# A change to a kernel

A Trainium2 kernel in raw Bass. Each change is traced through the code before it is run; then its result is given, and at the end why.

## The inputs

From the reference program:

~~~python
kernel_name = 'mk_gps_d1_gnn_r32_b9fa19'
~~~

The reference program's inputs, by name, type and shape:

~~~text
x: float32 [3125, 256]
src: int32 [50000]
dst: int32 [50000]
L0_gnn_W: float32 [256, 256]
L0_gnn_att_src: float32 [8, 32]
L0_gnn_att_dst: float32 [8, 32]
L0_gnn_bias: float32 [256]
L0_gnn_W_res: float32 [256, 256]
L0_gnn_ln1_g: float32 [256]
L0_gnn_ln1_b: float32 [256]
L0_gnn_ln2_g: float32 [256]
L0_gnn_ln2_b: float32 [256]
L0_gnn_ffn_w1: float32 [256, 1024]
L0_gnn_ffn_b1: float32 [1024]
L0_gnn_ffn_w2: float32 [1024, 256]
L0_gnn_ffn_b2: float32 [256]
L0_mix_t: float32 [4]
L0_mix_w_qkv: float32 [256, 384]
L0_mix_mem_kv: float32 [2, 4, 32, 4]
L0_mix_w_out: float32 [128, 256]
L0_mix_b_out: float32 [256]
L0_mix_g_out: float32 [256]
L0_mix_g_pre: float32 [256]
L0_ffn_Wr: float32 [256, 8]
L0_ffn_br: float32 [8]
L0_ffn_ln_g: float32 [8, 256]
L0_ffn_ln_b: float32 [8, 256]
L0_ffn_W1: float32 [8, 256, 1024]
L0_ffn_b1: float32 [8, 1024]
L0_ffn_W2: float32 [8, 1024, 256]
L0_ffn_b2: float32 [8, 256]
~~~

## The kernel

This version passes the check below. Parts that the changes do not touch are left out, as marked.

~~~python
from contextlib import ExitStack
import concourse.bass as bass
from concourse import mybir
P = 128
F32 = mybir.dt.float32
BF16 = mybir.dt.bfloat16
I32 = mybir.dt.int32
ALU = mybir.AluOpType
ACT = mybir.ActivationFunctionType
AX_X = mybir.AxisListType.X
RMAX = bass.bass_isa.ReduceOp.max
N = 3125
E = 50000
D = 256
KT = D // P
TILES = -(-N // P)
NP = TILES * P
FULL = N // P
REST = N - FULL * P
GH, GHD = 8, 32
MH, MHD, MEM = 4, 32, 4
MC = MH * MHD
# ... lines 23 to 26 left out
JG = 4
EG = JG * P
GROUPS = -(-E // EG)
GFULL = E // EG
GREST = E - GFULL * EG
ITEMS = GROUPS + TILES - 1
RING = 3
GRING = 4
# ... lines 35 to 40 left out
LAST, OWN, NEXT = range(3)
NEED_BITS, NEED_PER = ITEMS.bit_length(), GRING
NEED = -(-GROUPS // NEED_PER) * NEED_PER
BACK, FIELDS = 2, 4
BLOCK_BITS = (TILES - 1).bit_length()
WORDS = ITEMS + 2
# ... lines 47 to 52 stand in the diff
    def __init__(self, w1h, w1l, w2h, w2l):
        self.w1h, self.w1l, self.w2h, self.w2l = w1h, w1l, w2h, w2l
class Chain:
    def __init__(self, eng, sem, n=0):
        self.eng, self.sem, self.n = eng, sem, n
# ... lines 58 to 61 left out
def by_pairs(eng, lo, hi, body):
    pairs = (hi - lo) // 2
    if pairs:
        with eng.Fori(0, pairs) as m:
            body(m * 2 + lo, lo % 2)
            body(m * 2 + (lo + 1), (lo + 1) % 2)
    if (hi - lo) % 2:
        body(hi - 1, (hi - 1) % 2)
# ... lines 70 to 73 left out
def field(nc, eng, word, at, top):
    return within(nc, eng, (word >> at) & ((1 << top.bit_length()) - 1), top)
# ... lines 76 to 80 left out
def after(eng, sem, n):
    if not (isinstance(n, int) and n <= 0):
        eng.wait_ge(sem, n)
def row_on_all(v):
    return v.rearrange("(a d) -> a d", a=1).to_broadcast([P, v.shape[0]])
def setup_and_nodes(nc, k, a):
    with ExitStack() as own, nc.Block() as block:
        def sb(name, shape, dt=F32):
            return own.enter_context(nc.sbuf_tensor(name, shape, dt))
        def ps(name, shape):
            return own.enter_context(nc.psum_tensor(name, shape, F32))
        def sem(name):
            return own.enter_context(nc.semaphore(name))
# ... lines 94 to 96 left out
        gbias = sb("gbias", [P, D])
        att = sb("att", [P, 2, D])
        g1c = sb("g1c", [P, 3, KT])
# ... lines 100 to 105 stand in the diff
        start_b = sb("start_b", [P, 1])
        cnt_sb = sb("cnt_sb", [P, TILES + 1])
        step_b = sb("step_b", [P, P])
        mask_g = sb("mask_g", [P, 1])
        need_f = sb("need_f", [1, NEED])
        need_i = sb("need_i", [1, NEED], I32)
        weight = sb("weight", [P, FIELDS])
# ... lines 113 to 121 left out
        an = sb("an", [P, 2, D])
# ... lines 123 to 133 left out
        kexp_t = sb("kexp_t", [P, 2, P])
# ... lines 135 to 138 left out
        qmax = sb("qmax", [P, TILES * MH])
        qsum = sb("qsum", [P, TILES * MH])
        ps_a = [ps(f"ps_a{i}", [P, KT, P]) for i in range(2)]
# ... lines 142 to 147 stand in the diff
            sem(n) for n in ("s_edge_f", "s_edge_t", "s_edge_out", "s_below", "s_cnt", "s_steps", "s_items"))
        s_dve, s_scale, s_an, s_bn, s_ta, s_tb, s_at, s_bt, s_hr, s_qkv, s_hr_out, s_qkv_out = (
            sem(n) for n in ("s_dve", "s_scale", "s_an", "s_bn", "s_ta", "s_tb", "s_at", "s_bt", "s_hr", "s_qkv",
                             "s_hr_out", "s_qkv_out"))
        s_nodes, s_gmax, s_gall, s_zself, s_wself, s_kmax, s_kexp, s_kt, s_kt_out, s_ctx = (
            sem(n) for n in ("s_nodes", "s_gmax", "s_gall", "s_zself", "s_wself", "s_kmax", "s_kexp", "s_kt",
                             "s_kt_out", "s_ctx"))
        s_var, s_root = sem("s_var"), sem("s_root")
        s_ctx_n, s_ctx_t, s_ctx_to, s_cw, s_q0, s_q1, s_act = (
# ... lines 157 to 170 stand in the diff
            sp.dma_start(wout[:], a.m_wout).then_inc(s_w, 16)
            for n, v in enumerate((a.ln1_g, a.ln1_b, a.m_gpre)):
                sp.dma_start(g1c[:, n, :], cols(v)).then_inc(s_row, 16)
# ... lines 174 to 179 left out
            sp.dma_start(k.rows_in.rearrange("(t p) d -> p t d", p=P),
                         zero_row[:].unsqueeze(1).to_broadcast([P, MOE_STEPS * WIDE, D])).then_inc(s_zeroed, 16)
            sp.wait_ge(s_edge_f, 1)
            sp.dma_start(k.dst_f, edge_f[0:GROUPS, 1, :]).then_inc(s_dstf, 16)
            sp.wait_ge(s_qkv_out, TILES)
            sp.dma_start(keys[:, N:N + MEM], a.m_mem[0].rearrange("h d m -> (h d) m")).then_inc(s_memkv, 16)
            sp.dma_start(vals[REST:REST + MEM, FULL, 0:MC], a.m_mem[1].rearrange("h d m -> m (h d)")).then_inc(s_memkv, 16)
            sp.wait_ge(s_nodes, 1)
# ... lines 188 to 192 left out
        def _(pool):
            nc.gpsimd.memset(edge_i[:, 0, :], 0).then_inc(s_clear, 1)
            nc.gpsimd.memset(edge_i[:, 1, :], NP + P).then_inc(s_clear, 1)
            nc.gpsimd.memset(k.acc[:, FULL, :], 0.0).then_inc(s_clear, 1)
            nc.gpsimd.iota(k.pidx[:], pattern=[[0, 1]], base=0, channel_multiplier=1,
                           allow_small_or_imprecise_dtypes=True).then_inc(s_iota, 1)
            nc.gpsimd.iota(k.iota_n[:], pattern=[[1, NP]], base=0, channel_multiplier=0,
                           allow_small_or_imprecise_dtypes=True).then_inc(s_iota, 1)
            nc.gpsimd.iota(k.node_id[:], pattern=[[P, TILES]], base=0, channel_multiplier=1,
                           allow_small_or_imprecise_dtypes=True).then_inc(s_iota, 1)
            nc.gpsimd.iota(edge0[:], pattern=[[EG, GROUPS]], base=0, channel_multiplier=0,
                           allow_small_or_imprecise_dtypes=True).then_inc(s_iota, 1)
            nc.gpsimd.iota(mask_g[:], pattern=[[0, 1]], base=0, channel_multiplier=EG,
                           allow_small_or_imprecise_dtypes=True).then_inc(s_iota, 1)
            nc.gpsimd.memset(vals[:, :, MC:MC + 1], 1.0).then_inc(s_iota, 1)
            nc.gpsimd.memset(need_f[:], 0.0).then_inc(s_iota, 1)
            nc.gpsimd.memset(zero_row[:], 0.0).then_inc(s_iota, 1)
            pool.wait_ge(s_gmax, 1)
            nc.gpsimd.partition_all_reduce(gmax[:, 1, :], gmax[:, 0, :], P, RMAX).then_inc(s_gall, 1)
# ... lines 212 to 218 stand in the diff
            link(nc.vector.tensor_tensor(st_b[:], stats[:, :, 2], stats[:, :, 5], ALU.add))
            link(nc.vector.scalar_tensor_tensor(out=st_v[:], in0=st_a[:], scalar=D / 4.0, in1=st_b[:], op0=ALU.mult,
# ... lines 221 to 225 left out
            link(nc.vector.reciprocal(st_a[:], rstd[:]))
# ... lines 227 to 229 left out
            link(nc.vector.reciprocal(rstd[:], st_b[:]))
            link(nc.vector.tensor_scalar(rstd[:], rstd[:], 2.0, None, ALU.mult))
        @block.vector
        def _(dve):
            link = Chain(dve, s_dve)
            link(nc.vector.memset(k.ones[:], 1.0))
            link(nc.vector.memset(head_mask[:], 0.0))
            for h in range(MH):
# ... lines 238 to 279 stand in the diff
                                        ALU.subtract, ALU.mult)
            by_pairs(dve, 0, TILES - 1, norm0)
            link(nc.vector.tensor_scalar(k.xn0[:, TILES - 1, :], k.acc[:, TILES - 1, :], mean[:, TILES - 1:TILES],
# ... lines 283 to 285 left out
            nc.vector.scalar_tensor_tensor(out=rms[:], in0=st_b[:], scalar=float(D), in1=st_v[:], op0=ALU.mult,
                                           op1=ALU.add).then_inc(s_var, 1)
            dve.wait_ge(s_root, 3)
# ... lines 289 to 300 stand in the diff
                    m = nc.vector.tensor_scalar(an_t[:, par, kt, :], ps_a[par][:, kt, :], g1c[:, 0, kt:kt + 1],
                                                g1c[:, 1, kt:kt + 1], ALU.mult, ALU.add)
# ... lines 303 to 332 stand in the diff
            link(nc.vector.scalar_tensor_tensor(out=k.node_am[:, :, GH:2 * GH], in0=zself[:], scalar=SLOPE,
                                                in1=zself[:], op0=ALU.mult, op1=ALU.max))
# ... lines 335 to 339 left out
            link(nc.vector.tensor_reduce(kmax[:, 0:1], keys[:, 0:N + MEM], AX_X, ALU.max))
            nc.vector.tensor_scalar(kmax[:, 1:2], kmax[:, 0:1], -1.0, None, ALU.mult).then_inc(s_kmax, 1)
            qv = k.q[:].rearrange("p t (h d) -> p (t h) d", h=MH)
# ... lines 343 to 355 stand in the diff
                hv = k.agg[:, t0:t1, 0:D].rearrange("p t (h d) -> p t h d", h=GH)
# ... lines 357 to 362 stand in the diff
                                           op0=ALU.mult, op1=ALU.mult).then_inc(s_ctx_n, 1)
            dve.wait_ge(s_ctx_t, 1)
# ... lines 365 to 374 stand in the diff
                act.wait_ge(s_var, n + 1)
                nc.scalar.activation(v[:], v[:], ACT.Sqrt).then_inc(s_root, 1)
            act.wait_ge(s_scale, 1)
            act.wait_ge(s_row, 16 * 11)
# ... lines 379 to 385 stand in the diff
                    m = nc.scalar.activation(bn_t[:, par, kt, :], ps_b[par][:, kt, :], ACT.Copy, scale=g1c[:, 2, kt:kt + 1])
# ... lines 387 to 439 stand in the diff
            def turn(i, par):
                pe.wait_ge(s_an, i + 1)
                after(pe, s_at, i - 1)
                for kt in range(KT):
                    m = nc.tensor.transpose(ps_a[par][:, kt, :], an[:, par, kt * P:(kt + 1) * P], k.ident[:])
                m.then_inc(s_ta, 1)
                pe.wait_ge(s_bn, i + 1)
                after(pe, s_bt, i - 1)
                for kt in range(KT):
                    m = nc.tensor.transpose(ps_b[par][:, kt, :], bn[:, par, kt * P:(kt + 1) * P], k.ident[:])
                m.then_inc(s_tb, 1)
            def products(i, par):
                pe.wait_ge(s_at, i + 1)
                after(pe, s_hr_out, i - 1)
                for kt in range(KT):
                    m = nc.tensor.matmul(ps_hr[par][:], an_t[:, par, kt, :], w_hr[:, kt, :], start=(kt == 0),
                                         stop=(kt == KT - 1))
                m.then_inc(s_hr, 1)
                pe.wait_ge(s_bt, i + 1)
                after(pe, s_qkv_out, i - 1)
# ... lines 460 to 469 left out
            def node(i, par):
                turn(i + 1, 1 - par)
                products(i, par)
            turn(0, 0)
            node(0, 0)
# ... lines 475 to 480 stand in the diff
            def key_turn(i, par):
                pe.wait_ge(s_kexp, i + 1)
                after(pe, s_kt_out, i - 1)
                nc.tensor.transpose(ps_a[par][:, 0, :], kexp[:, par, :], k.ident[:]).then_inc(s_kt, 1)
            def context(i, par, first=False, last=False):
                pe.wait_ge(s_kt_out, i + 1)
                nc.tensor.matmul(ps_hr[0][:, 0:MC + 1], kexp_t[:, par, :], vals[:, i, :], start=first,
                                 stop=last).then_inc(s_ctx, 1)
# ... lines 489 to 491 left out
            def both(i, par):
                key_turn(i + 1, 1 - par)
                context(i, par)
            by_pairs(pe, 1, TILES - 1, both)
            context(TILES - 1, (TILES - 1) % 2, last=True)
            pe.wait_ge(s_ctx_n, 1)
            nc.tensor.transpose(ps_a[0][:, 0, :], ctx_n[:], k.ident[:]).then_inc(s_ctx_t, 1)
            pe.wait_ge(s_ctx_to, 1)
            nc.tensor.matmul(ps_hr[1][:, 0:D], ctx_t[:], wout[:], start=True, stop=True).then_inc(s_cw, 1)
def graph_items(nc, k, a):
    with ExitStack() as own, nc.Block() as block:
        def sb(name, shape, dt=F32):
            return own.enter_context(nc.sbuf_tensor(name, shape, dt))
        def sem(name):
            return own.enter_context(nc.semaphore(name))
        rows = sb("rows", [P, GRING, JG, ROW])
        index = sb("index", [P, GRING, JG], I32)
        dst_all = sb("dst_all", [P, GRING, EG])
        sel = sb("sel", [P, RING, JG, P])
        sel_t = sb("sel_t", [P, RING, EG])
        wx = sb("wx", [P, RING, JG, ROW])
        z = sb("z", [P, RING, 4, JG, GH])
        ps_am = [own.enter_context(nc.psum_tensor(f"ps_am{i}", [P, JG, 2 * GH], F32)) for i in range(RING)]
        ps_sum = [own.enter_context(nc.psum_tensor(f"ps_sum{i}", [P, ROW], F32)) for i in range(RING)]
        s_row = [sem(f"s_row{i}") for i in range(GRING)]
        s_dst = [sem(f"s_dst{i}") for i in range(GRING)]
# ... lines 518 to 521 left out
        def groups(eng, name, issue, landed):
            def turn(m, slots):
                for slot in range(slots):
                    n = slot % NEED_PER
                    if n == 0:
                        word = eng.value_load(k.need[0:1, bass.ds(m * (GRING // NEED_PER) + slot // NEED_PER, 1)], min_val=0,
                                              max_val=(1 << NEED_BITS * NEED_PER) - 1)
                    eng.wait_ge(s_wx, (word >> (NEED_BITS * n)) & ((1 << NEED_BITS) - 1))
                    eng.sem_inc(s_turn[name], 1)
                    issue(m * GRING + slot, slot)
                    landed((slot - 1) % GRING, m - (slot == 0))
            for slot in range(GRING):
# ... lines 534 to 536 left out
            with eng.Fori(0, GROUPS // GRING - 1) as m:
                turn(m + 1, GRING)
            turn(GROUPS // GRING, GROUPS % GRING)
            landed((GROUPS - 1) % GRING, (GROUPS - 1) // GRING)
        @block.gpsimd
        def _(pool):
            def gather(g, slot):
                nc.gpsimd.tensor_copy(index[:, slot, :], k.src_i[:, :, g]).then_inc(s_index, 1)
                pool.wait_ge(s_index, g + 1)
                pool.sem_inc(s_turn["index"], 1)
                for j in range(JG):
                    nc.gpsimd.indirect_dma_start(rows[:, slot, j, :], None, k.table, bass.IndirectOffsetOnAxis(
# ... lines 549 to 551 left out
        def _(sp):
            def spread(g, slot):
                sp.dma_start(dst_all[:, slot, :], k.dst_f[bass.ds(g, 1), :].to_broadcast([P, EG])).then_inc(s_dst[slot], 16)
            def landed(slot, turn):
                sp.wait_ge(s_dst[slot], (turn + 1) * 16)
                sp.sem_inc(s_dst_in, 1)
                sp.wait_ge(s_row[slot], (turn + 1) * (16 * JG))
                sp.sem_inc(s_rows_in, 1)
            groups(sp, "sp", spread, landed)
        def blocks(eng, i, lo):
            words, found = {}, {}
            def block(n):
                at = (n - lo) // FIELDS
                if at not in words:
                    words[at] = eng.value_load(k.items[0:1, bass.ds(i + (lo + at * FIELDS + BACK + 1), 1)], min_val=0,
                                               max_val=(1 << BLOCK_BITS * FIELDS) - 1)
                if n not in found:
                    found[n] = field(nc, eng, words[at], BLOCK_BITS * ((n - lo) % FIELDS), TILES - 1)
                return found[n]
            return block
        def group(eng, i, b):
            return within(nc, eng, (i - b) & ((1 << GROUPS.bit_length()) - 1), GROUPS - 1)
        @block.vector
        def _(dve):
            def select_t(i, s, g, slot, b):
                dve.wait_ge(s_dst_in, g + 1)
                after(dve, s_am, i - 2)
                nc.vector.tensor_scalar(sel_t[:, s, :], dst_all[:, slot, :], k.node_id[:, bass.ds(b, 1)], None,
                                        ALU.is_equal).then_inc(s_sel_t, 1)
            def weigh(i, s, slot):
                dve.wait_ge(s_w, i + 1)
                nc.vector.tensor_tensor(
                    wx[:, s, :, 0:D].rearrange("p j (h d) -> p j h d", h=GH),
                    rows[:, slot, :, 0:D].rearrange("p j (h d) -> p j h d", h=GH),
                    wx[:, s, :, D:ROW].unsqueeze(3).to_broadcast([P, JG, GH, GHD]), ALU.mult).then_inc(s_wx, 1)
            def add(i, s, b):
                dve.wait_ge(s_sum, i + 1)
                after(dve, s_add, i)
                nc.vector.tensor_tensor(k.agg[:, b, :], k.agg[:, b, :], ps_sum[s][:], ALU.add).then_inc(s_add, 1)
            def step(i, s, b, back=BACK, ahead=True):
# ... lines 592 to 595 left out
                nc.vector.tensor_tensor(zz[:, 0], rows[:, g & (GRING - 1), :, D:ROW], ps_am[s][:, :, 0:GH],
# ... lines 597 to 604 left out
                if back:
                    weigh(i - 1, (s - 1) % RING, group(dve, i - 1, b(-1)) & (GRING - 1))
                if back == BACK:
                    add(i - 2, (s - 2) % RING, b(-2))
                if ahead:
                    g = group(dve, i + 2, b(2))
                    select_t(i + 2, (s + 2) % RING, g, g & (GRING - 1), b(2))
# ... lines 612 to 618 left out
            select_t(1, 1, g, g & (GRING - 1), b(1))
# ... lines 620 to 624 left out
            for n in range(BACK):
                step(end + n, n, lambda at: b(n + at), ahead=False)
            weigh(end + 1, 1, group(dve, end + 1, b(1)) & (GRING - 1))
# ... lines 628 to 630 left out
        def _(act):
            def select(i, s, g, b):
                after(act, s_sum, i - 2)
                for j in range(JG):
                    m = nc.scalar.activation(sel[:, s, j, :], k.iota_n[:, bass.ds(b * P, P)], ACT.Abs, scale=-1.0,
                                             bias=k.dst_e[:, j, bass.ds(g, 1)])
                m.then_inc(s_abs, 1)
                act.wait_ge(s_abs, i + 1)
                nc.scalar.activation(sel[:, s], sel[:, s], ACT.Relu, scale=-1.0, bias=k.ones[:, 0:1]).then_inc(s_sel, 1)
            def weights(i, s):
                act.wait_ge(s_z, i + 1)
                nc.scalar.activation(wx[:, s, :, D:ROW], z[:, s, 3], ACT.Exp).then_inc(s_w, 1)
# ... lines 643 to 658 left out
        def _(pe):
            def shares(i, s, b):
                pe.wait_ge(s_sel_t, i + 1)
                after(pe, s_z, i - 2)
                for j in range(JG):
# ... lines 664 to 666 left out
            def sums(i, s):
                pe.wait_ge(s_wx, i + 1)
                pe.wait_ge(s_sel, i + 1)
                after(pe, s_add, i - 2)
                for j in range(JG):
                    m = nc.tensor.matmul(ps_sum[s][:], sel[:, s, j, :], wx[:, s, j, :], start=(j == 0), stop=(j == JG - 1))
# ... lines 673 to 689 left out
def feed_forward(nc, sb, ps, sem, n, width, name, gelu, weights, b1, xin, s_xin, gain, words=None):
# ... lines 691 to 700 left out
    s_turned, s_gained, s_xhi, s_x, s_up, s_gelu, s_hhi, s_h = (
        sem(name + v) for v in ("_turned", "_gained", "_xhi", "_x", "_up", "_gelu", "_hhi", "_h"))
    f.s_down, f.s_y, f.s_turned = sem(name + "_down"), sem(name + "_y"), s_turned
    def word(eng, i):
        return None if words is None else words(eng, i)
    def turn(pe, i, par):
        pe.wait_ge(s_xin, i + 1)
        after(pe, s_x, i)
        for kt in range(KT):
            for w in range(width):
                m = nc.tensor.transpose(ps_x[:, kt, w * P:(w + 1) * P], xin[:, par, w, kt * P:(kt + 1) * P], f.ident)
        m.then_inc(s_turned, 1)
    def up(pe, i, par, w):
        pe.wait_ge(s_x, i + 1)
        for q in range(2):
            after(pe, s_gelu, i * 2 + (q - 1))
# ... lines 717 to 723 left out
    def down(pe, i, par, w):
        after(pe, f.s_y, i - 1)
# ... lines 726 to 748 left out
    def act_program(act):
        def step(i, par):
            bias = b1(act, word(act, i))
            for q in range(2):
# ... lines 753 to 760 left out
                nc.scalar.copy(hh[:, par, q * half:(q + 1) * half], hf[:, q]).then_inc(s_hhi, 1)
# ... lines 762 to 764 left out
    def split_x(dve, i, par, w, which=NEXT):
# ... lines 766 to 777 left out
        nc.vector.tensor_tensor(xl[:, par], from_[:], xh[:, par], ALU.subtract).then_inc(s_x, 1)
# ... lines 779 to 784 left out
        def step(i, par, ahead=True):
# ... lines 786 to 808 left out
def row_sums(nc, dve, link, t, src):
    if src is not None:
        def one(i, _):
# ... lines 812 to 817 left out
    link(nc.vector.scalar_tensor_tensor(out=t.sq[:], in0=t.a[:], scalar=D / 4.0, in1=t.b[:], op0=ALU.mult, op1=ALU.add))
# ... lines 819 to 841 left out
def nodes_finish(nc, k, a):
    with ExitStack() as own, nc.Block() as block:
        def sb(name, shape, dt=F32):
            return own.enter_context(nc.sbuf_tensor(name, shape, dt))
        def ps(name, shape):
            return own.enter_context(nc.psum_tensor(name, shape, F32))
        def sem(name):
            return own.enter_context(nc.semaphore(name))
# ... lines 850 to 864 left out
        f.ident = k.ident[:]
# ... lines 866 to 873 left out
        def _(pool):
            nc.gpsimd.tensor_tensor(k.acc[:], k.acc[:], k.xn0[:], ALU.add).then_inc(s_base, 1)
# ... lines 876 to 879 left out
        def _(pe):
            def turn(i, par):
                pe.wait_ge(s_qcopy, i + 1)
                after(pe, s_qt_out, i - 1)
                nc.tensor.transpose(f.ps_y[par][:, 0, 0:P], qs[:, par, 0, 0:P], k.ident[:]).then_inc(s_qt, 1)
            def mix(i, par):
# ... lines 886 to 889 left out
                nc.tensor.matmul(out, k.ones[0:1, :], k.bout[0:1, :], start=False, stop=True).then_inc(s_mix, 1)
# ... lines 891 to 902 left out
        def _(act):
            def step(i, par):
                after(act, s_qt, i - 1)
                nc.scalar.copy(qs[:, par, 0, 0:P], k.q[:, i, :]).then_inc(s_qcopy, 1)
            def out(i, par):
                act.wait_ge(s_qt, i + 1)
                after(act, s_mix, i - 1)
                nc.scalar.copy(qt[:, par, :], f.ps_y[par][:, 0, 0:P]).then_inc(s_qt_out, 1)
            def mixed(i, par):
# ... lines 912 to 915 left out
                nc.scalar.activation(squares[:, par, :], rows, ACT.Square, accum_out=norm[:, bass.ds(i, 1)]).then_inc(s_mix_out, 1)
# ... lines 917 to 930 left out
            nc.scalar.copy(w.w1h[:], raw1[:].rearrange("p k (m b) -> p k b m", b=HB)).then_inc(s_whi, 1)
            nc.scalar.copy(w.w2h[:], raw2[:]).then_inc(s_whi, 1)
# ... lines 933 to 940 left out
        def _(dve):
# ... lines 942 to 965 left out
            base = link.n
            def before(i, par):
# ... lines 968 to 975 left out
                nc.vector.tensor_tensor(k.acc[:, i, :], k.acc[:, i, :], xin[:, par, 0, :], ALU.add).then_inc(s_acc, 1)
            def leave(i, par, *_):
                dve.wait_ge(f.s_down, i + 1)
                dve.wait_ge(s_acc, i + 1)
                nc.vector.tensor_tensor(k.acc[:, i, :], k.acc[:, i, :], f.ps_y[par][:, 0, :], ALU.add).then_inc(f.s_y, 1)
            f.dve(dve, before, leave)
def route(nc, k, a):
    with ExitStack() as own, nc.Block() as block:
        def sb(name, shape, dt=F32):
            return own.enter_context(nc.sbuf_tensor(name, shape, dt))
        def ps(name, shape):
            return own.enter_context(nc.psum_tensor(name, shape, F32))
        def sem(name):
            return own.enter_context(nc.semaphore(name))
# ... lines 990 to 999 left out
        logit, eq, enc, o1, o2, both, rank, total, incl = (
# ... lines 1001 to 1025 left out
        def _(sp):
            sp.dma_start(wr[:], a.e_Wr.rearrange("(k p) e -> p k e", p=P)).then_inc(s_small, 16)
            sp.dma_start(br[:], row_on_all(a.e_br)).then_inc(s_small, 16)
            def load(e, par):
                after(sp, s_lo1, e - 1)
                sp.dma_start(raw1[par][:], a.e_W1[bass.ds(e, 1), :, :].rearrange("e (k p) h -> p (e k) h", p=P)).then_inc(
                    s_raw1[par], 16)
                after(sp, s_lo2, e)
                sp.dma_start(raw2[0][:], a.e_W2[bass.ds(e, 1), :, :].rearrange("e (p b) d -> p (e b) d", b=HB)).then_inc(
# ... lines 1035 to 1063 left out
        def _(act):
            roots(nc, act, t, 1, 1)
            def out(i, par):
                act.wait_ge(s_turned, i + 1)
                after(act, s_logit, i - 1)
                nc.scalar.copy(xt_t[:, par], ps_t[par][:]).then_inc(s_xt_t, 1)
# ... lines 1070 to 1074 left out
            nc.scalar.activation(best[:, 2, :], best[:, 2, :], ACT.Exp).then_inc(s_exp, 1)
            def high(e, par):
                act.wait_ge(s_raw1[par], e * 8 + (16 - 8 * par))
                nc.scalar.copy(k.w1[:, e, 0], raw1[par][:].rearrange("p k (m b) -> p k b m", b=HB)).then_inc(s_hi1, 1)
                act.wait_ge(s_raw2, (e + 1) * 16)
                nc.scalar.copy(k.w2[:, e, 0], raw2[0][:]).then_inc(s_hi2, 1)
            by_pairs(act, 0, EXP, high)
        @block.tensor
        def _(pe):
# ... lines 1084 to 1106 left out
            nc.tensor.matmul(ps_n[:], k.ones[:], both[:], start=True, stop=True).then_inc(s_rank, 1)
        @block.vector
        def _(dve):
# ... lines 1110 to 1141 left out
            nc.vector.tensor_tensor(both[:], o1[:], o2[:], ALU.add).then_inc(s_both, 1)
# ... lines 1143 to 1181 left out
            base = link.n
            PER_EXPERT = TILES // EXP
            assert PER_EXPERT >= 2
            def counted(i, par):
# ... lines 1186 to 1205 left out
def experts(nc, k, a):
    with ExitStack() as own, nc.Block() as block:
        def sb(name, shape, dt=F32):
            return own.enter_context(nc.sbuf_tensor(name, shape, dt))
        def ps(name, shape):
            return own.enter_context(nc.psum_tensor(name, shape, F32))
        def sem(name):
            return own.enter_context(nc.semaphore(name))
# ... lines 1214 to 1221 left out
        def word(eng, i):
# ... lines 1223 to 1225 left out
        def weights(pe, w):
            both = (expert(pe, w, which) for which in (OWN, LAST))
# ... lines 1228 to 1233 left out
        f.ident = k.ident[:]
        @block.gpsimd
        def _(pool):
# ... lines 1237 to 1239 left out
            def load(i, par):
                after(pool, f.s_turned, i - 1)
                pool.sem_inc(s_pool, 1)
                pool.dma_start(xin[:, par], k.rows_in[bass.ds(i * MP, MP), :].rearrange("(p w) d -> p w d", w=WIDE)).then_inc(s_load[par], 16)
# ... lines 1244 to 1250 left out
        def _(sp):
# ... lines 1252 to 1257 left out
            def store(i, par):
                sp.wait_ge(f.s_y, i + 1)
                sp.dma_start(k.rows_out[bass.ds(i * MP, MP), :].rearrange("(p w) d -> p w d", w=WIDE), y[:, par]).then_inc(s_store[par], 16)
# ... lines 1261 to 1280 left out
def combine(nc, k, a):
    with ExitStack() as own, nc.Block() as block:
        def sb(name, shape, dt=F32):
            return own.enter_context(nc.sbuf_tensor(name, shape, dt))
        def sem(name):
            return own.enter_context(nc.semaphore(name))
# ... lines 1287 to 1312 left out
        def _(dve):
            def total(i, par):
                dve.wait_ge(s_got, i + 1)
                nc.vector.scalar_tensor_tensor(out=k.acc[:, i, :], in0=got[:, par, 0, :], scalar=k.share[:, i, 0:1],
                                               in1=k.acc[:, i, :], op0=ALU.mult, op1=ALU.add).then_inc(s_first, 1)
                dve.wait_ge(s_first, i + 1)
                nc.vector.scalar_tensor_tensor(out=k.acc[:, i, :], in0=got[:, par, 1, :], scalar=k.share[:, i, 1:2],
                                               in1=k.acc[:, i, :], op0=ALU.mult, op1=ALU.add).then_inc(s_sum, 1)
            by_pairs(dve, 0, TILES, total)
        @block.sync
        def _(sp):
            def store(i, par):
                sp.wait_ge(s_sum, i + 1)
                sp.dma_start(a.out[bass.ds(i * P, P), :], k.acc[:, i, :]).then_inc(s_out, 16)
            by_pairs(sp, 0, FULL, store)
            sp.wait_ge(s_sum, TILES)
            sp.dma_start(a.out[FULL * P:N, :], k.acc[0:REST, FULL, :]).then_inc(s_out, 16)
# ... lines 1330 to 1375 left out
        k.ident = keep(top, "ident", [P, P])
        k.ones = keep(top, "ones", [P, P])
        k.pidx = keep(top, "pidx", [P, 1])
        k.acc = keep(top, "acc", [P, TILES, D])
# ... lines 1380 to 1431 left out
~~~

## The check

Each version is built for the chip and then run in the instruction-level simulator with its race detector on. The run must end, and the outputs must be finite and agree with the reference within bounds. A version can fail by a data race, a semaphore race, a deadlock, NaN or inf, wrong values, a read of memory that it has not written, or a refusal by the build. The simulator fills memory that was never written with NaN and refuses most reads of bytes that still belong to an earlier tile.

## Change 1, to the kernel above

~~~diff
--- before.py
+++ after.py
@@ -47,6 +47,7 @@
 EPS = 1e-5
 SLOPE = 0.2
 BIG = 1e30
+HALF = FULL // 4 * 2
 class Names:
     pass
 class Weights:
@@ -100,6 +101,7 @@
         edge_i = sb("edge_i", [P, 2, EG], I32)
         edge_f = sb("edge_f", [P, 2, EG])
         below = sb("below", [P, TILES])
+        edge_less = sb("edge_less", [P, EG])
         edge0 = sb("edge0", [P, GROUPS])
         small = sb("small", [P, P])
         start_g = sb("start_g", [P, 1])
@@ -142,6 +144,7 @@
         ps_b = [ps(f"ps_b{i}", [P, KT, P]) for i in range(2)]
         ps_hr = [ps(f"ps_hr{i}", [P, 2 * D]) for i in range(2)]
         ps_qkv = [ps(f"ps_qkv{i}", [P, 3 * MC]) for i in range(2)]
+        s_x2 = sem("s_x2")
         s_x, s_w, s_row, s_edge, s_tab = (sem(n) for n in ("s_x", "s_w", "s_row", "s_edge", "s_tab"))
         s_clear, s_iota, s_dstf, s_memkv = (sem(n) for n in ("s_clear", "s_iota", "s_dstf", "s_memkv"))
         s_edge_f, s_edge_t, s_edge_out, s_below, s_cnt, s_steps, s_items = (
@@ -157,14 +160,15 @@
             sem(n) for n in ("s_ctx_n", "s_ctx_t", "s_ctx_to", "s_cw", "s_q0", "s_q1", "s_act"))
         @block.sync
         def _(sp):
+            sp.dma_start(k.acc[:, 0:HALF, :], a.x[0:HALF * P, :].rearrange("(t p) d -> p t d", p=P)).then_inc(s_x, 16)
             sp.wait_ge(s_clear, 2)
             for n, v in enumerate((a.src, a.dst)):
                 sp.dma_start(edge_i[0:GFULL, n, :], v[0:GFULL * EG].rearrange("(g e) -> g e", e=EG)).then_inc(s_edge, 16)
                 sp.dma_start(edge_i[GFULL:GROUPS, n, 0:GREST],
                              v[GFULL * EG:E].rearrange("(g e) -> g e", g=1)).then_inc(s_edge, 16)
             sp.wait_ge(s_clear, 3)
-            sp.dma_start(k.acc[:, 0:FULL, :], a.x[0:FULL * P, :].rearrange("(t p) d -> p t d", p=P)).then_inc(s_x, 16)
-            sp.dma_start(k.acc[0:REST, FULL, :], a.x[FULL * P:N, :]).then_inc(s_x, 16)
+            sp.dma_start(k.acc[:, HALF:FULL, :], a.x[HALF * P:FULL * P, :].rearrange("(t p) d -> p t d", p=P)).then_inc(s_x2, 16)
+            sp.dma_start(k.acc[0:REST, FULL, :], a.x[FULL * P:N, :]).then_inc(s_x2, 16)
             sp.dma_start(w_hr[:, :, 0:D], a.g_W.rearrange("(k p) n -> p k n", p=P)).then_inc(s_w, 16)
             sp.dma_start(w_hr[:, :, D:2 * D], a.g_Wres.rearrange("(k p) n -> p k n", p=P)).then_inc(s_w, 16)
             sp.dma_start(w_qkv[:], a.m_qkv.rearrange("(k p) n -> p k n", p=P)).then_inc(s_w, 16)
@@ -212,7 +216,10 @@
         def layer_stats(dve, link, src, n):
             def one(t, _):
                 nc.vector.bn_stats(stats[:, t, :], src[:, t, :])
-            by_pairs(dve, 0, TILES - 1, one)
+            by_pairs(dve, 0, HALF, one)
+            if n == 1:
+                dve.wait_ge(s_x2, 32)
+            by_pairs(dve, HALF, TILES - 1, one)
             link(nc.vector.bn_stats(stats[:, TILES - 1, :], src[:, TILES - 1, :]))
             link(nc.vector.tensor_tensor(st_a[:], stats[:, :, 1], stats[:, :, 4], ALU.subtract))
             link(nc.vector.tensor_tensor(st_a[:], st_a[:], st_a[:], ALU.mult))
@@ -238,42 +245,7 @@
                 link(nc.vector.memset(head_mask[MHD * h:MHD * h + MHD, MHD * h:MHD * h + MHD], float(MHD) ** -0.5))
             dve.wait_ge(s_iota, 8)
             link(nc.vector.tensor_scalar(k.ident[:], k.iota_n[:, 0:P], k.pidx[:, 0:1], None, ALU.is_equal))
-            dve.wait_ge(s_edge, 64)
-            nc.vector.tensor_copy(edge_f[:], edge_i[:]).then_inc(s_edge_f, 1)
-            dve.wait_ge(s_edge_f, 1)
-            for b in range(TILES):
-                link(nc.vector.tensor_scalar(an[0:GROUPS, :, :].rearrange("p a b -> p (a b)"), edge_f[0:GROUPS, 1, :],
-                                             float(P * b), 0.0, ALU.is_lt, ALU.add,
-                                             accum_out=below[0:GROUPS, b:b + 1]))
-            nc.vector.tensor_copy(small[0:1, 0:1], below[0:1, 0:1]).then_inc(s_below, 1)
-            dve.wait_ge(s_edge_t, 1)
-            nc.vector.tensor_copy(k.src_i[:], ps_hr[0][:, 0:JG * GROUPS].rearrange("p (j g) -> p j g", j=JG)).then_inc(s_edge_out, 1)
-            nc.vector.tensor_copy(k.dst_e[:], ps_hr[1][:, 0:JG * GROUPS].rearrange("p (j g) -> p j g", j=JG)).then_inc(s_edge_out, 1)
-            dve.wait_ge(s_cnt, 1)
-            link(nc.vector.tensor_copy(cnt_sb[:, 0:TILES], ps_a[0][:, 0, 0:TILES]))
-            link(nc.vector.tensor_copy(cnt_sb[0:TILES, TILES:TILES + 1], ps_a[0][0:TILES, 1, 0:1]))
-            link(nc.vector.tensor_scalar(small[:, 0:TILES - 1], cnt_sb[:, 1:TILES], mask_g[:, 0:1], 0.0, ALU.is_le,
-                                         ALU.add, accum_out=start_g[:]))
-            link(nc.vector.tensor_tensor(start_g[:], start_g[:], k.pidx[:], ALU.add))
-            link(nc.vector.tensor_scalar(small[0:TILES, 0:GROUPS - 1], edge0[0:TILES, 1:GROUPS],
-                                         cnt_sb[0:TILES, TILES:TILES + 1], 0.0, ALU.is_lt, ALU.add,
-                                         accum_out=start_b[0:TILES, :]))
-            link(nc.vector.tensor_tensor(start_b[0:TILES, :], start_b[0:TILES, :], k.pidx[0:TILES, :], ALU.add))
-            link(nc.vector.tensor_scalar(step_b[0:TILES, :], k.iota_n[0:TILES, 0:P], start_b[0:TILES, 0:1], None, ALU.is_ge))
-            link(nc.vector.tensor_scalar(weight[:, 0:1], k.pidx[:], 1.0, None, ALU.is_ge))
-            for n in range(1, FIELDS):
-                m = nc.vector.tensor_scalar(weight[:, n:n + 1], k.pidx[:], 1.0, float(1 << n * BLOCK_BITS), ALU.is_ge, ALU.mult)
-            m.then_inc(s_steps, 1)
-            dve.wait_ge(s_items, 1)
-            link(nc.vector.tensor_copy(k.items[:], ps_a[1][0:1, 0, 0:WORDS]))
-            link(nc.vector.tensor_copy(need_f[0:1, GRING:GROUPS], ps_b[1][0:1, 0, 0:GROUPS - GRING]))
-            ni = need_i[0:1, :].rearrange("p (m s) -> p m s", s=NEED_PER)
-            link(nc.vector.tensor_copy(need_i[:], need_f[:]))
-            for n in range(1, NEED_PER):
-                link(nc.vector.tensor_scalar(ni[:, :, n], ni[:, :, n], n * NEED_BITS, None, ALU.logical_shift_left))
-                link(nc.vector.tensor_tensor(ni[:, :, 0], ni[:, :, 0], ni[:, :, n], ALU.bitwise_or))
-            link(nc.vector.tensor_copy(k.need[:], ni[:, :, 0]))
-            dve.wait_ge(s_x, 32)
+            dve.wait_ge(s_x, 16)
             layer_stats(dve, link, k.acc, 1)
             def norm0(t, _):
                 nc.vector.tensor_scalar(k.xn0[:, t, :], k.acc[:, t, :], mean[:, bass.ds(t, 1)], rstd[:, bass.ds(t, 1)],
@@ -289,12 +261,18 @@
             link(nc.vector.tensor_scalar(rms[:], rms[:], 1e-12, None, ALU.max))
             link(nc.vector.reciprocal(rms[:], rms[:]))
             nc.vector.tensor_scalar(rms[:], rms[:], float(D) ** 0.5, None, ALU.mult).then_inc(s_scale, 1)
+            dve.wait_ge(s_edge, 64)
+            nc.vector.tensor_copy(edge_f[:], edge_i[:]).then_inc(s_edge_f, 1)
+            dve.wait_ge(s_edge_f, 1)
+            dve.wait_ge(s_edge_t, 1)
+            nc.vector.tensor_copy(k.src_i[:], ps_hr[0][:, 0:JG * GROUPS].rearrange("p (j g) -> p j g", j=JG)).then_inc(s_edge_out, 1)
+            nc.vector.tensor_copy(k.dst_e[:], ps_hr[1][:, 0:JG * GROUPS].rearrange("p (j g) -> p j g", j=JG)).then_inc(s_edge_out, 1)
             dve.wait_ge(s_row, 16 * 11)
             def an_of(i, par):
                 after(dve, s_ta, i - 1)
                 nc.vector.tensor_scalar(an[:, par, :], k.xn0[:, i, :], mean[:, bass.ds(i, 1)], rstd[:, bass.ds(i, 1)],
                                         ALU.subtract, ALU.mult).then_inc(s_an, 1)
-            def node(i, par, ahead=True):
+            def gained(i, par, ahead=True):
                 dve.wait_ge(s_ta, i + 1)
                 after(dve, s_hr, i - 1)
                 for kt in range(KT):
@@ -303,30 +281,55 @@
                 m.then_inc(s_at, 1)
                 if ahead:
                     an_of(i + 2, par)
+            def node(i, par):
                 dve.wait_ge(s_hr, i + 1)
                 nc.vector.tensor_tensor(k.res[:, i, :], ps_hr[par][:, D:2 * D], gbias[:], ALU.add)
                 link(nc.vector.tensor_copy(k.agg[:, i, 0:D], ps_hr[par][:, 0:D]))
-                nc.vector.tensor_copy(small[:, 0:1], small[:, 1:2]).then_inc(s_hr_out, 1)
+                nc.vector.tensor_copy(small[:, 0:1], k.ones[:, 0:1]).then_inc(s_hr_out, 1)
                 nc.vector.tensor_tensor(prod[:, 0, :], k.agg[:, i, 0:D], att[:, 0, :], ALU.mult)
                 link(nc.vector.tensor_tensor(prod[:, 1, :], k.agg[:, i, 0:D], att[:, 1, :], ALU.mult))
                 nc.vector.tensor_reduce(k.agg[:, i, D:ROW], prod[:, 0, :].rearrange("p (h d) -> p h d", h=GH), AX_X, ALU.add)
                 link(nc.vector.tensor_reduce(k.node_am[:, i, 0:GH], prod[:, 1, :].rearrange("p (h d) -> p h d", h=GH),
                                              AX_X, ALU.add))
+                link(nc.vector.tensor_scalar(edge_less[0:GROUPS, :], edge_f[0:GROUPS, 1, :], k.iota_n[0:GROUPS, bass.ds(i * P, 1)],
+                                             0.0, ALU.is_lt, ALU.add, accum_out=below[0:GROUPS, bass.ds(i, 1)]))
+            def both(i, par):
+                gained(i + 1, 1 - par)
+                node(i, par)
             an_of(0, 0)
             an_of(1, 1)
-            node(0, 0)
-            node(1, 1)
-            base, per = link.n, 3
+            gained(0, 0)
+            both(0, 0)
+            both(1, 1)
+            base, per = link.n, 4
             def counted(i, par):
                 link.n = (i - 2) * per + base
-                node(i, par)
-            by_pairs(dve, 2, TILES - 2, counted)
-            link.n = base + per * (TILES - 4)
-            node(TILES - 2, (TILES - 2) % 2, False)
-            node(TILES - 1, (TILES - 1) % 2, False)
-            nc.vector.tensor_copy(small[:, 0:1], small[:, 1:2]).then_inc(s_nodes, 1)
+                both(i, par)
+            by_pairs(dve, 2, TILES - 3, counted)
+            link.n = base + per * (TILES - 5)
+            for i in range(TILES - 3, TILES):
+                if i + 1 < TILES:
+                    gained(i + 1, (i + 1) % 2, False)
+                node(i, i % 2)
+            nc.vector.tensor_copy(small[:, 0:1], k.ones[:, 0:1]).then_inc(s_nodes, 1)
+            nc.vector.tensor_copy(small[:, 0:1], k.ones[:, 0:1]).then_inc(s_below, 1)
             nc.vector.tensor_reduce(gmax[:, 0, :], k.agg[:, :, D:ROW].rearrange("p t h -> p h t"), AX_X,
                                     ALU.max).then_inc(s_gmax, 1)
+            dve.wait_ge(s_cnt, 1)
+            link(nc.vector.tensor_copy(cnt_sb[:, 0:TILES], ps_b[0][:, 0, 0:TILES]))
+            link(nc.vector.tensor_copy(cnt_sb[0:TILES, TILES:TILES + 1], ps_b[0][0:TILES, 1, 0:1]))
+            link(nc.vector.tensor_scalar(small[:, 0:TILES - 1], cnt_sb[:, 1:TILES], mask_g[:, 0:1], 0.0, ALU.is_le,
+                                         ALU.add, accum_out=start_g[:]))
+            link(nc.vector.tensor_tensor(start_g[:], start_g[:], k.pidx[:], ALU.add))
+            link(nc.vector.tensor_scalar(small[0:TILES, 0:GROUPS - 1], edge0[0:TILES, 1:GROUPS],
+                                         cnt_sb[0:TILES, TILES:TILES + 1], 0.0, ALU.is_lt, ALU.add,
+                                         accum_out=start_b[0:TILES, :]))
+            link(nc.vector.tensor_tensor(start_b[0:TILES, :], start_b[0:TILES, :], k.pidx[0:TILES, :], ALU.add))
+            link(nc.vector.tensor_scalar(step_b[0:TILES, :], k.iota_n[0:TILES, 0:P], start_b[0:TILES, 0:1], None, ALU.is_ge))
+            link(nc.vector.tensor_scalar(weight[:, 0:1], k.pidx[:], 1.0, None, ALU.is_ge))
+            for n in range(1, FIELDS):
+                m = nc.vector.tensor_scalar(weight[:, n:n + 1], k.pidx[:], 1.0, float(1 << n * BLOCK_BITS), ALU.is_ge, ALU.mult)
+            m.then_inc(s_steps, 1)
             dve.wait_ge(s_gall, 1)
             link(nc.vector.tensor_tensor(zself[:], k.node_am[:, :, 0:GH],
                                          gmax[:, 1:2, :].to_broadcast([P, TILES, GH]), ALU.add))
@@ -343,13 +346,15 @@
             link(nc.vector.tensor_reduce(qmax[:], qv, AX_X, ALU.max))
             nc.vector.tensor_tensor(qv, qv, qmax[:].unsqueeze(2).to_broadcast([P, TILES * MH, MHD]),
                                     ALU.subtract).then_inc(s_q0, 1)
-            def key_tile(i, par):
-                dve.wait_ge(s_kt, i + 1)
-                after(dve, s_ctx, i - 1)
-                nc.vector.tensor_copy(kexp_t[:, par, :], ps_a[par][:, 0, :]).then_inc(s_kt_out, 1)
-            key_tile(0, 0)
-            key_tile(1, 1)
-            by_pairs(dve, 2, TILES, key_tile)
+            dve.wait_ge(s_items, 1)
+            link(nc.vector.tensor_copy(k.items[:], ps_b[1][0:1, 0, 0:WORDS]))
+            link(nc.vector.tensor_copy(need_f[0:1, GRING:GROUPS], ps_b[1][0:1, 1, 0:GROUPS - GRING]))
+            ni = need_i[0:1, :].rearrange("p (m s) -> p m s", s=NEED_PER)
+            link(nc.vector.tensor_copy(need_i[:], need_f[:]))
+            for n in range(1, NEED_PER):
+                link(nc.vector.tensor_scalar(ni[:, :, n], ni[:, :, n], n * NEED_BITS, None, ALU.logical_shift_left))
+                link(nc.vector.tensor_tensor(ni[:, :, 0], ni[:, :, 0], ni[:, :, n], ALU.bitwise_or))
+            link(nc.vector.tensor_copy(k.need[:], ni[:, :, 0]))
             dve.wait_ge(s_tab, 16)
             dve.wait_ge(s_wself, 1)
             for t0, t1 in ((0, 13), (13, TILES)):
@@ -357,6 +362,10 @@
                 link(nc.vector.tensor_tensor(hv, hv, zself2[:, t0:t1, :].unsqueeze(3).to_broadcast([P, t1 - t0, GH, GHD]),
                                              ALU.mult))
             link(nc.vector.tensor_copy(k.agg[:, :, D:ROW], zself2[:]))
+            dve.wait_ge(s_q1, 1)
+            link(nc.vector.tensor_reduce(qsum[:], qv, AX_X, ALU.add))
+            link(nc.vector.reciprocal(qsum[:], qsum[:]))
+            link(nc.vector.tensor_tensor(qv, qv, qsum[:].unsqueeze(2).to_broadcast([P, TILES * MH, MHD]), ALU.mult))
             dve.wait_ge(s_ctx, TILES)
             link(nc.vector.reciprocal(rz[:], ps_hr[0][:, MC:MC + 1]))
             nc.vector.scalar_tensor_tensor(out=ctx_n[:], in0=ps_hr[0][:, 0:MC], scalar=rz[:, 0:1], in1=head_mask[:],
@@ -365,10 +374,6 @@
             nc.vector.tensor_copy(ctx_t[:], ps_a[0][:, 0, :]).then_inc(s_ctx_to, 1)
             dve.wait_ge(s_cw, 1)
             link(nc.vector.tensor_copy(k.cw[:], ps_hr[1][:, 0:D]))
-            dve.wait_ge(s_q1, 1)
-            link(nc.vector.tensor_reduce(qsum[:], qv, AX_X, ALU.add))
-            link(nc.vector.reciprocal(qsum[:], qsum[:]))
-            link(nc.vector.tensor_tensor(qv, qv, qsum[:].unsqueeze(2).to_broadcast([P, TILES * MH, MHD]), ALU.mult))
         @block.scalar
         def _(act):
             for n, v in enumerate((rstd, rstd, rms)):
@@ -379,7 +384,7 @@
             def bn_of(i, par):
                 after(act, s_tb, i - 1)
                 nc.scalar.activation(bn[:, par, :], k.xn0[:, i, :], ACT.Copy, scale=rms[:, bass.ds(i, 1)]).then_inc(s_bn, 1)
-            def node(i, par, ahead=True):
+            def gained(i, par, ahead=True):
                 act.wait_ge(s_tb, i + 1)
                 after(act, s_qkv, i - 1)
                 for kt in range(KT):
@@ -387,53 +392,59 @@
                 m.then_inc(s_bt, 1)
                 if ahead:
                     bn_of(i + 2, par)
+            def node(i, par):
                 act.wait_ge(s_qkv, i + 1)
                 nc.scalar.copy(k.q[:, i, :], ps_qkv[par][:, 0:MC])
                 nc.scalar.copy(vals[:, i, 0:MC], ps_qkv[par][:, MC:2 * MC])
                 nc.scalar.copy(keys[:, bass.ds(i * P, P)], ps_qkv[par][:, 2 * MC:3 * MC]).then_inc(s_qkv_out, 1)
+            def both(i, par):
+                gained(i + 1, 1 - par)
+                node(i, par)
             bn_of(0, 0)
             bn_of(1, 1)
-            node(0, 0)
-            node(1, 1)
-            by_pairs(act, 2, TILES - 2, node)
-            node(TILES - 2, (TILES - 2) % 2, False)
-            node(TILES - 1, (TILES - 1) % 2, False)
+            gained(0, 0)
+            both(0, 0)
+            both(1, 1)
+            by_pairs(act, 2, TILES - 3, both)
+            for i in range(TILES - 3, TILES):
+                if i + 1 < TILES:
+                    gained(i + 1, (i + 1) % 2, False)
+                node(i, i % 2)
             act.wait_ge(s_zself, 1)
             nc.scalar.activation(zself2[:], zself[:], ACT.Exp).then_inc(s_wself, 1)
             act.wait_ge(s_kmax, 1)
             def key_exp(i, par):
                 after(act, s_kt, i - 1)
                 nc.scalar.activation(kexp[:, par, :], keys[:, bass.ds(i * P, P)], ACT.Exp, bias=kmax[:, 1:2]).then_inc(s_kexp, 1)
+            def key_out(i, par):
+                act.wait_ge(s_kt, i + 1)
+                after(act, s_ctx, i - 1)
+                nc.scalar.copy(kexp_t[:, par, :], ps_a[par][:, 0, :]).then_inc(s_kt_out, 1)
+            def key_tile(i, par):
+                key_exp(i + 1, 1 - par)
+                key_out(i, par)
             key_exp(0, 0)
-            key_exp(1, 1)
-            by_pairs(act, 2, TILES - 1, key_exp)
+            key_tile(0, 0)
+            key_tile(1, 1)
+            by_pairs(act, 2, HALF, key_tile)
+            act.wait_ge(s_q0, 1)
+            qf = k.q[:].rearrange("p t c -> p (t c)")
+            nc.scalar.activation(qf, qf, ACT.Exp).then_inc(s_q1, 1)
+            by_pairs(act, HALF, TILES - 2, key_tile)
             par = (TILES - 1) % 2
             act.wait_ge(s_kt, TILES - 2)
             nc.scalar.activation(kexp[:, par, 0:REST + MEM], keys[:, N - REST:N + MEM], ACT.Exp, bias=kmax[:, 1:2])
             nc.scalar.activation(kexp[:, par, REST + MEM:P], k.ones[:, REST + MEM:P], ACT.Copy, scale=0.0).then_inc(s_kexp, 1)
-            act.wait_ge(s_q0, 1)
-            qf = k.q[:].rearrange("p t c -> p (t c)")
-            nc.scalar.activation(qf, qf, ACT.Exp).then_inc(s_q1, 1)
+            key_out(TILES - 2, TILES % 2)
+            key_out(TILES - 1, par)
         @block.tensor
         def _(pe):
             pe.wait_ge(s_edge_f, 1)
-            pe.wait_ge(s_below, 1)
             for n in range(2):
                 for j in range(JG):
                     m = nc.tensor.transpose(ps_hr[n][:, j * GROUPS:(j + 1) * GROUPS],
                                             edge_f[0:GROUPS, n, j * P:(j + 1) * P], k.ident[0:GROUPS, 0:GROUPS])
             m.then_inc(s_edge_t, 1)
-            nc.tensor.matmul(ps_a[0][:, 0, 0:TILES], k.ones[0:GROUPS, :], below[0:GROUPS, :], start=True, stop=True)
-            nc.tensor.matmul(ps_a[0][0:TILES, 1, 0:1], below[0:GROUPS, :], k.ones[0:GROUPS, 0:1], start=True,
-                             stop=True).then_inc(s_cnt, 1)
-            pe.wait_ge(s_steps, 1)
-            word = ps_a[1][0:1, 0, :]
-            for n in reversed(range(FIELDS)):
-                gap = FIELDS - 1 - n
-                nc.tensor.matmul(word[:, gap:WORDS], weight[0:TILES, n:n + 1], step_b[0:TILES, 0:WORDS - gap],
-                                 start=(gap == 0), stop=(n == 0))
-            nc.tensor.matmul(ps_b[1][0:1, 0, 0:GROUPS - GRING], start_g[:, 0:1], k.ident[:, 1:1 + GROUPS - GRING],
-                             start=True, stop=True).then_inc(s_items, 1)
             pe.wait_ge(s_edge_out, 2)
             pe.wait_ge(s_scale, 1)
             pe.wait_ge(s_w, 64)
@@ -475,6 +486,19 @@
             node(1, 1)
             by_pairs(pe, 2, TILES - 1, node)
             products(TILES - 1, (TILES - 1) % 2)
+            pe.wait_ge(s_below, 1)
+            pe.wait_ge(s_bt, TILES)
+            nc.tensor.matmul(ps_b[0][:, 0, 0:TILES], k.ones[0:GROUPS, :], below[0:GROUPS, :], start=True, stop=True)
+            nc.tensor.matmul(ps_b[0][0:TILES, 1, 0:1], below[0:GROUPS, :], k.ones[0:GROUPS, 0:1], start=True,
+                             stop=True).then_inc(s_cnt, 1)
+            pe.wait_ge(s_steps, 1)
+            word = ps_b[1][0:1, 0, :]
+            for n in reversed(range(FIELDS)):
+                gap = FIELDS - 1 - n
+                nc.tensor.matmul(word[:, gap:WORDS], weight[0:TILES, n:n + 1], step_b[0:TILES, 0:WORDS - gap],
+                                 start=(gap == 0), stop=(n == 0))
+            nc.tensor.matmul(ps_b[1][0:1, 1, 0:GROUPS - GRING], start_g[:, 0:1], k.ident[:, 1:1 + GROUPS - GRING],
+                             start=True, stop=True).then_inc(s_items, 1)
             pe.wait_ge(s_hr_out, TILES)
             pe.wait_ge(s_at, TILES)
             pe.wait_ge(s_memkv, 32)
~~~

### Trace

1. Hunks in order.
 - Constants: HALF = 24 // 4 * 2 = 12. With N=3125, FULL=24, REST=53, TILES=25, GROUPS=98 and WORDS=124.
 - Buffers: `edge_less` [P, 512] fp32 and semaphore `s_x2` are new.
 - SP: the x load is split. Tiles 0..11 go first on `s_x`; tiles 12..23 and the tail go on `s_x2`.
 - `layer_stats`: the loop is split at 12, with a wait on `s_x2` when n is 1.
 - DVE: edge work moves after the norm; `below` is counted once per node tile; node work is split into `gained` and `node`; the counts go to `ps_b[0]` and the words to `ps_b[1]`; `key_tile` goes away; the q normalisation moves earlier.
 - ACT: the same `gained`/`node` split, the key copies taken over, and the q exponential placed mid-loop.
 - PE: count and word matmuls move after `products(24)`.

2. Split x load. The first DMA writes `k.acc[:, 0:12, :]` with no wait. Pool's memset writes only `k.acc[:, FULL, :]`, tile 24, so the bytes are disjoint; the tail DMA still follows `sp.wait_ge(s_clear, 3)`. Can DVE read too early? `s_x` gets one DMA (16) and is waited at 16. `s_x2` gets two (32) and is waited at 32 before tiles 12..23 and tile 24. Each wait equals its semaphore's total, so partial completions cannot satisfy it. Both loops run six pairs, and n=1 is the call on `k.acc`.

3. Edge conversion later. SP blocks on `s_edge_f` before storing `k.dst_f`. Does DVE need anything issued after that, before `edge_f`? It needs `s_iota`, `s_x`, `s_x2`, `s_root` and `s_edge`; the printed loads for `s_x`, `s_x2` and `s_edge` precede that SP wait, ACT gives the roots and Pool raises `s_iota`. The `s_row` loads are partly left out, but their wait follows the `s_edge_f` increment. PE lost `s_below` before its transposes; `k.ident` was completed by a waited `link` before `s_edge_f`, so that wait covers it.

4. DVE node pipeline. `an_of(0)`, `an_of(1)`, `gained(0)` (wants s_ta 1, issues `an_of(2)`), then `gained(1)`, `node(0)`.
 PE runs turn 0, turn 1, products 0, turn 2, products 1. `gained(1)` wants s_ta 2 and no s_hr; turn 1 needs only the first `an`/`bn` values. `node(0)` wants s_hr 1, and products 0 has s_at 1.
 Middle, i=10: `gained(11)` wants s_ta 12 and s_hr 10. Turn 11 comes after products 9, which asks s_hr_out 8 and s_qkv_out 8, both earlier trips. No cycle appears.
 The last loop trip is i=21: `gained(22)` issues `an_of(24)`. The tail does gained 23, node 22, gained 24, node 23, node 24. `an_t[par]` at tile i waits s_hr i-1, meaning product i-2 has finished.

5. Is the chain count right? `node` has four `link` calls: agg copy, second product, node_am reduction, edge count. `gained` has none. per=4; the loop covers 2..21, 20 tiles; afterwards `link.n = base + 4*(25-5)` = base+80. It matches.

6. New edge count. The scalar is `k.iota_n[0:GROUPS, bass.ds(i * P, 1)]`, value 128i, column at most 3072 of 3200. It replaces `float(P * b)` with the same number. iota_n is covered by `dve.wait_ge(s_iota, 8)`, and eight such increments are printed. A pointer scalar with `accum_out` is the form the `mask_g` line uses. `edge_less` is rewritten each trip only after the previous count's link. All 25 columns of `below` are written.

7. `small[:, 0:1]` is now copied from `k.ones`. The count results no longer fill `small` first, so its column 1 would be unwritten; `k.ones` was memset at the start, which closes that read.
 The `s_nodes` and `s_below` copies are adjacent and write the same column. Does that race? The Trainium skill's VectorE page calls DVE strict FIFO, and says the next op does not start until the pipe empties; its warning concerns a read after write. Here the second writes the same 1.0 and reads only `k.ones`. No reader of the column intervenes; the later `small` write follows `s_cnt`, which follows `s_below`.

8. PSUM reuse. `pe.wait_ge(s_bt, TILES)` proves ACT has finished reading both `ps_b` buffers before the count matmuls. Two single-matmul groups then share `ps_b[0]`'s bank. In `ps_b[1]`, the four-matmul word group finishes before the start_g matmul with start=True. Would the latter destroy the words? The PSUM page states that first_mm clears bits, not data, and nothing accumulates into the words afterwards. Words take 124 of 128 columns, the need row 94. DVE reads them after `s_items`, and later PE work uses ps_a and ps_hr, hence no bank collision.

9. Waits there: DVE raises `s_below`, gets `s_cnt`, raises `s_steps`, then does zself, kmax and q subtraction before `s_items`. PE needs only `s_below`, `s_bt` and `s_steps` to raise it. `k.need`'s construction is unchanged.

10. Key loop on ACT. First: key_exp 0, key_exp 1, key_out 0 (s_kt 1), key_exp 2 (s_kt 1), key_out 1.
 Middle i=12: key_exp 13 wants s_kt 12; key_out 12 wants s_kt 13 and s_ctx 11. PE's `both(i)` does key_turn i+1, wanting s_kexp i+2 (given before key_out i) and s_kt_out i, then context i. This advances. PE's opening lines are left out.
 Last: the loop 12..22 has five pairs plus body(22, 0), creating kexp 23. Tile 24 waits s_kt 23, so transpose 22 has left slot 0. Then key_out(23, 1), key_out(24, 0). Counts reach 25.
 `ps_a` is rewritten only after `s_kt_out` i-1, which ACT increments on its reading copy.

11. q path. ACT waits `s_q0` mid-loop; DVE reaches it without needing later ACT key work. DVE waits `s_q1` before reducing; ACT's remaining key tiles need PE only. The final `ps_a[0]` transpose follows `s_ctx_n`, which follows s_ctx 25, and context 24 required key_out 24.

12. `edge_less` adds 2 KiB per partition; the full allocation list is left out, so no total can be formed.

13. No failing line was found. The riskiest new access is the shared `ps_b[1]` bank, closed by `pe.wait_ge(s_bt, TILES)` and by the word group finishing before the next start. Residual doubt is the unformed SBUF total and the adjacent `small` writes. The forecast is that this version should pass.

Verdict before the run: it passes the check (chance of passing: 83 in 100).

### Result

The version failed with a data race.

~~~text
RaceCondition: Single-core race (core 0)
WRITE(small) without proper synchronization with prior op WRITE(small) which is DVE instruction #392, but this WRITE is only synchronized with DVE instructions through #391.
Prior Instruction I-651 : DVE TensorCopy wait:S[s_dve]>=137 out=[dt.float32@small_set:[[128, 128], [1, 1]]] in=[dt.float32@ones_set:[[128, 128], [1, 1]]]  update:S[s_nodes]++1
Current Instruction I-652 : DVE TensorCopy out=[dt.float32@small_set:[[128, 128], [1, 1]]] in=[dt.float32@ones_set:[[128, 128], [1, 1]]]  update:S[s_below]++1
~~~

## Why change 1 failed

Another version passed the same check. Against the failing version:

~~~diff
--- before.py
+++ after.py
@@ -311,8 +311,8 @@
                 if i + 1 < TILES:
                     gained(i + 1, (i + 1) % 2, False)
                 node(i, i % 2)
-            nc.vector.tensor_copy(small[:, 0:1], k.ones[:, 0:1]).then_inc(s_nodes, 1)
-            nc.vector.tensor_copy(small[:, 0:1], k.ones[:, 0:1]).then_inc(s_below, 1)
+            nc.vector.tensor_copy(small[:, P - 2:P - 1], k.ones[:, 0:1]).then_inc(s_nodes, 1)
+            nc.vector.tensor_copy(small[:, P - 1:P], k.ones[:, 0:1]).then_inc(s_below, 1)
             nc.vector.tensor_reduce(gmax[:, 0, :], k.agg[:, :, D:ROW].rearrange("p t h -> p h t"), AX_X,
                                     ALU.max).then_inc(s_gmax, 1)
             dve.wait_ge(s_cnt, 1)
~~~

Two neighbouring DVE copies write the same bytes:

`nc.vector.tensor_copy(small[:, 0:1], k.ones[:, 0:1]).then_inc(s_nodes, 1)`
`nc.vector.tensor_copy(small[:, 0:1], k.ones[:, 0:1]).then_inc(s_below, 1)`

The first is I-651 (DVE #392) and carries `S[s_dve]>=137`. The second, I-652, carries no wait. No wait on `s_nodes` stands before it on DVE, so it is known to follow completion only through #391. The deciding rule comes from the message: on DVE, a later write to overlapping bytes must be synchronised with the earlier one, even though both are on one engine.

In the passing kernel the `s_below` copy stood far earlier, writing `small[0:1, 0:1]`, with `dve.wait_ge(s_edge_t, 1)` and many links before the `s_nodes` copy.

The repair moves the copies to `small[:, P - 2:P - 1]` and `small[:, P - 1:P]`, columns 126 and 127. They are disjoint from each other and from the later writes of columns 0..23 and 0..96. This cures the overlap.

On a chip the printed code shows no harm: both copies write 1.0, no printed line reads `small` afterwards, and each semaphore is still incremented. Only the checker objects (no chip run).

The trace in hindsight. Step 7 found the exact pair, asked "Does that race?", and closed it wrongly with "strict FIFO, and says the next op does not start until the pipe empties". Queue order was taken as completion order. The Trainium skill's VectorE page does not itself say strict FIFO, as step 7 claimed (the TensorE and PSUM pages do), and it adds that an op that is not held starts earlier. Under its model these two copies, with the same start quadrants for input and output, are not held by one another. That the value is the same and nobody reads it bears on harm, not on the checker's ordering rule.

The printed code would have shown it: the kernel puts a `link` or a wait between dependent DVE accesses, and nothing stands between these two writes of column 0. Step 13 listed "the adjacent `small` writes" as residual doubt yet forecast a pass. The other recounted numbers hold: eight `s_iota` increments, four links per node, base+80, and the key loop's five pairs plus tile 22.

To carry over. When marker copies that only raise semaphores are brought next to each other on one engine, check that their destinations are disjoint or that a wait separates them. For such copies, queue order and equal values do not satisfy this race detector.
